# A change to a kernel

A Trainium2 kernel in raw Bass. Each change is traced through the code before it is run; then its result is given, and at the end why.

## The inputs

From the reference program:

~~~python
kernel_name = 'mk_gps_d2_gnn_r16_1d46fa'
~~~

The reference program's inputs, by name, type and shape:

~~~text
x: float32 [3125, 256]
src: int32 [100000]
dst: int32 [100000]
L0_gnn_W_ae: float32 [256, 512]
L0_gnn_b_ae: float32 [512]
L0_gnn_W1: float32 [512, 512]
L0_gnn_b1: float32 [512]
L0_gnn_W2: float32 [512, 256]
L0_gnn_b2: float32 [256]
L0_mix_Wq: float32 [256, 256]
L0_mix_Wkv: float32 [512, 256]
L0_mix_Wproj: float32 [256, 256]
L0_mix_bproj: float32 [256]
L0_ffn_W_gat: float32 [256, 16]
L0_ffn_att_src: float32 [4, 4]
L0_ffn_att_dst: float32 [4, 4]
L0_ffn_b_gat: float32 [16]
L0_ffn_ln_gamma: float32 [16]
L0_ffn_ln_beta: float32 [16]
L0_ffn_W1: float32 [4, 256, 512]
L0_ffn_b1: float32 [4, 512]
L0_ffn_W2: float32 [4, 512, 256]
L0_ffn_b2: float32 [4, 256]
L0_ffn_edge_index: int32 [2, 65536]
L1_gnn_W1: float32 [256, 256]
L1_gnn_W2: float32 [256, 256]
L1_mix_Wqkv: float32 [768, 256]
L1_mix_bqkv: float32 [768]
L1_mix_Wproj: float32 [256, 256]
L1_mix_bproj: float32 [256]
L1_mix_temperature: float32 [1, 8, 1, 1]
L1_ffn_Wr: float32 [256, 8]
L1_ffn_br: float32 [8]
L1_ffn_W1: float32 [8, 256, 256]
L1_ffn_b1: float32 [8, 256]
L1_ffn_g1: float32 [8, 256]
L1_ffn_be1: float32 [8, 256]
L1_ffn_m1: float32 [8, 256]
L1_ffn_v1: float32 [8, 256]
L1_ffn_W2: float32 [8, 256, 256]
L1_ffn_b2: float32 [8, 256]
L1_ffn_g2: float32 [8, 256]
L1_ffn_be2: float32 [8, 256]
L1_ffn_m2: float32 [8, 256]
L1_ffn_v2: float32 [8, 256]
L1_ffn_Wo: float32 [8, 256, 256]
L1_ffn_bo: float32 [8, 256]
~~~

## The kernel

This version passes the check below. Parts that the changes do not touch are left out, as marked.

~~~python
from contextlib import ExitStack, contextmanager
import concourse.bass as bass
from concourse import mybir
ALU = mybir.AluOpType
ACT = mybir.ActivationFunctionType
F32 = mybir.dt.float32
F32R = mybir.dt.float32r
BF16 = mybir.dt.bfloat16
FP16 = mybir.dt.float16
I32 = mybir.dt.int32
I16 = mybir.dt.int16
AX = mybir.AxisListType
RMAX = bass.bass_isa.ReduceOp.max
ds = bass.ds
N = 3125
C = 256
T = 25
P = N // T
G = 5
TG = T // G
# ... lines 21 to 27 left out
GW = T * 25
HEADS = 8
DH = C // HEADS
# ... lines 31 to 38 left out
SLOTS = 128
# ... lines 40 to 53 left out
ACCS = 20
# ... lines 55 to 57 left out
X = DH + 1
def graph_kernel(nc, a, out):
    with ExitStack() as top:
        part_sems = []
        def sem(name):
            part_sems.append(nc.alloc_semaphore(name=name))
            return part_sems[-1]
# ... lines 65 to 68 left out
        def keep(name, shape, dt=F32):
            return top.enter_context(nc.sbuf_tensor(name, shape, dt))
        def dram(name, shape, dt=F32):
            return nc.dram_tensor(name, shape, dt, kind="Internal").ap()
        ps = top.enter_context(nc.psum_tensor("ps", [128, 8, 512], F32))
# ... lines 74 to 86 left out
        ident = keep("ident", [128, 128])
# ... lines 88 to 156 left out
        with ExitStack() as phase:
            def s(name, shape, dt=F32):
                return phase.enter_context(nc.sbuf_tensor(name, shape, dt))
# ... lines 160 to 166 left out
            with ExitStack() as prep, nc.Block() as block:
                def q(name, shape, dt=F32):
                    return prep.enter_context(nc.sbuf_tensor(name, shape, dt))
# ... lines 170 to 201 left out
                made = sem("prep_made")
# ... lines 203 to 357 left out
            with ExitStack() as build, nc.Block() as block:
                def q(name, shape, dt=F32):
                    return build.enter_context(nc.sbuf_tensor(name, shape, dt))
# ... lines 361 to 382 left out
                SUM_BANK = (0, 2, 4, 0, 2)
# ... lines 384 to 397 left out
                def _(dve):
# ... lines 399 to 402 left out
                    with dve.Fori(0, T) as tile:
                        for k in range(TG):
                            group = tile * TG + k
                            first, runs, before, _ = ranges_of(mybir.EngineType.DVE, group)
                            with dve.Fori(0, runs) as i:
                                for j in range(RUN):
                                    chunk = nc.s_assert_within(
# ... lines 410 to 429 left out
                def _(pe):
                    pe.sem_inc(hot_used, RUN)
                    with pe.Fori(0, T) as tile:
                        for k in range(TG):
                            group = tile * TG + k
                            _, runs, before, _ = ranges_of(mybir.EngineType.PE, group)
                            sums = psflat[0:P + 1, SUM_BANK[k] * 512:SUM_BANK[k] * 512 + GW]
# ... lines 437 to 451 left out
                def _(act):
# ... lines 453 to 456 left out
                    with act.Fori(0, T) as tile:
                        for k in range(TG):
# ... lines 459 to 465 left out
                            nc.scalar.activation(counts[0:P + 1, k, :],
                                                 psflat[0:P + 1, SUM_BANK[k] * 512:SUM_BANK[k] * 512 + GW],
                                                 ACT.Copy).then_inc(group_out, 1)
# ... lines 469 to 481 left out
        with sorting, nc.Block() as block:
            def q(name, shape, dt=F32):
                return sorting.enter_context(nc.sbuf_tensor(name, shape, dt))
# ... lines 485 to 518 left out
            made = sem("places_made")
# ... lines 520 to 549 left out
            def _(pool):
                def iota(out, n):
                    nc.gpsimd.iota(out, [[1, n]], base=0, channel_multiplier=0,
                                   allow_small_or_imprecise_dtypes=True).then_inc(made, 1)
# ... lines 554 to 556 left out
                nc.gpsimd.memset(later4[:], 0.0).then_inc(made, 1)
                nc.gpsimd.memset(ones16[:], 1.0).then_inc(made, 1)
                nc.gpsimd.memset(minus1[:], -1.0).then_inc(made, 1)
                nc.gpsimd.memset(slot_hot[:, 0, :], 0.0).then_inc(made, 1)
                nc.gpsimd.memset(row_hot[:, 0, :], 0.0).then_inc(made, 1)
                nc.gpsimd.tensor_copy(ident16[:], ident[:]).then_inc(made, 1)
                pool.wait_ge(made, 9)
                nc.gpsimd.affine_select(out=later4[:], in_=later4[:], compare_op=ALU.is_ge, fill=-2.0, base=0,
                                        pattern=[[0, 4], [-1, 128]], channel_multiplier=1).then_inc(made, 1)
# ... lines 566 to 594 left out
            def _(pe):
# ... lines 596 to 603 left out
                pe.wait_ge(made, 10)
# ... lines 605 to 611 left out
                def match(piece, i, four):
# ... lines 613 to 615 left out
                    for c in range(4):
                        cols = slice((four * 4 + c) * 128, (four * 4 + c + 1) * 128)
# ... lines 618 to 620 left out
                def fetch(piece, i):
                    alone(pe, pos_made, piece + 1)
                    for c in range(PIECE):
                        out = ps[:, 4 + i, c * OWNX:(c + 1) * OWNX]
                        cols = slice(c * 128, (c + 1) * 128)
# ... lines 626 to 637 left out
                def route(piece, four):
                    for c in range(four * 4, four * 4 + 4):
                        alone(pe, routes_made, piece * PIECE + (c + 1))
                        for bank, b, e in ROW_BANKS:
                            last = nc.tensor.matmul(ps[:, bank, 0:e - b], slot_hot[:, c % RING, :],
                                                    row_hot[:, c % RING, b:e], start=False, stop=True,
                                                    skip_group_check=True)
# ... lines 645 to 647 left out
                for bank, b, e in ROW_BANKS:
                    last = nc.tensor.matmul(ps[:, bank, 0:e - b], slot_hot[:, 0, :], row_hot[:, 0, b:e], start=True, stop=True,
                                            skip_group_check=True)
# ... lines 651 to 682 left out
            def _(act):
                with act.Fori(0, PIECES // 2) as two:
                    for i in range(2):
                        piece = two * 2 + i
                        alone(act, counted, piece + 3)
                        nc.scalar.activation(chunk_counts[:, 0:OWN, ds(piece * PIECE, PIECE)],
                                             ps[:, 4 + i, 0:PIECE * OWN].rearrange("p (c d) -> p d c", d=OWN),
                                             ACT.Copy).then_inc(counts_out, 1)
                for f in range(OWN // FIVE):
                    act.wait_ge(scanned, f + 1)
                    nc.scalar.activation(upto_hi[:, f * FIVE:(f + 1) * FIVE, :].rearrange("p d c -> p (d c)"),
                                         upto[f % 2][:], ACT.Copy).then_inc(hi_out, 1)
# ... lines 695 to 703 left out
                nc.scalar.activation(list_codes, psflat[:, 6 * 512:6 * 512 + LISTROWS], ACT.Copy).then_inc(codes_out, 1)
                act.wait_ge(list_back, 1)
                whole = LISTROWS // 128
                nc.scalar.activation(list_turned[:, 0:whole, :].rearrange("p r s -> p (r s)"), psflat[:, 0:whole * 128],
                                     ACT.Copy).then_inc(list_back_out, 1)
                nc.scalar.activation(list_turned[0:LISTROWS % 128, whole, :], psflat[0:LISTROWS % 128, whole * 128:whole * 128 + 128],
                                     ACT.Copy).then_inc(list_back_out, 1)
            @block.vector
            def _(dve):
# ... lines 713 to 723 left out
                dve.wait_ge(made, 10)
# ... lines 725 to 833 left out
        class FoldedWeights:
# ... lines 835 to 871 left out
            def evict(self, act):
                for c in range(2):
                    act.wait_ge(self.turned, c + 1)
                    nc.scalar.activation(self.w_aeT[:, :, c * 128:(c + 1) * 128],
                                         ps[:, 5 + c, :].rearrange("p (k n) -> p k n", k=4),
                                         ACT.Copy).then_inc(self.turned_out, 1)
                for c in range(2):
                    act.wait_ge(self.folded, c + 1)
                    nc.scalar.activation(self.w[:, c, :], ps[:, 5 + c, :], ACT.Copy).then_inc(self.folded_out, 1)
                act.wait_ge(self.folded, 3)
                nc.scalar.activation(self.b[:], ps[0:1, 7, :], ACT.Copy).then_inc(self.folded_out, 1)
        def layer_norm(tag, xnT, parts=None, spill=False, pool_program=None, fold=None):
            with ExitStack() as phase, nc.Block() as block:
                def s(name, shape, dt=F32):
                    return phase.enter_context(nc.sbuf_tensor(f"{tag}_{name}", shape, dt))
# ... lines 887 to 946 left out
                def _(act):
# ... lines 948 to 952 left out
                    with act.Fori(0, G) as g:
                        for j in range(TG):
                            t = g * TG + j
                            alone(act, transposed, t + (TG + 1))
                            nc.scalar.activation(xnT[:, :, ds(t * P, P)],
                                                 ps[:, j, 0:2 * P].rearrange("p (c n) -> p c n", c=2),
                                                 ACT.Copy).then_inc(copied, 1)
# ... lines 960 to 970 left out
        def aggregate_feed(tag, phase, parts, given=()):
# ... lines 972 to 990 left out
            def pad(dve):
                for b in range(count):
                    nc.vector.memset(atb[b][:, N:], 0.0).then_inc(padded, 1)
# ... lines 994 to 1018 left out
        def aggregate_and_transpose(tag, parts, aggT, sT):
            width = C + 1
            with ExitStack() as phase, nc.Block() as block:
# ... lines 1022 to 1028 left out
                def _(pe):
                    def turn(g, j, t):
                        pe.wait_ge(copied, t + (TURN_AHEAD[j]))
                        pe.wait_ge(taken, t + (TG + 1))
                        bank = 5 + j % 2
# ... lines 1034 to 1036 left out
                        nc.tensor.transpose(ps[0:1, bank, 2 * P:3 * P], rowsb[:, j, C:C + 1],
                                            ident[0:P, 0:P]).then_inc(turned, 1)
                    tensor(pe, begin(pe), turn)
                @block.scalar
                def _(act):
                    act.sem_inc(taken, TG)
                    with act.Fori(0, G) as g:
                        for j in range(TG):
                            t = g * TG + j
                            alone(act, summed, t + (TG + 1))
                            nc.scalar.activation(rowsb[:, j, 0:width], ps[0:P, j, 0:width], ACT.Copy,
                                                 scale=dinv[:, ds(t, 1)]).then_inc(taken, 1)
                @block.vector
                def _(dve):
                    def copy_out(j, t):
                        bank = 5 + j % 2
# ... lines 1053 to 1055 left out
                        nc.vector.tensor_copy(sT[0:1, ds(t * P, P)], ps[0:1, bank, 2 * P:3 * P]).then_inc(copied, 1)
# ... lines 1057 to 1106 left out
        with ExitStack() as layer:
# ... lines 1108 to 1110 left out
            with ExitStack() as conv:
# ... lines 1112 to 1119 left out
                with ExitStack() as phase, nc.Block() as block:
                    def s(name, shape, dt=F32):
                        return phase.enter_context(nc.sbuf_tensor(name, shape, dt))
# ... lines 1123 to 1137 left out
                    def _(pe):
                        pe.wait_ge(landed, 32)
                        with pe.Fori(0, G) as g:
                            piece = 0
                            for first, n in HALVES:
                                for m in range(4):
                                    pe.wait_ge(piece_out, g * 8 + (piece + 1))
                                    o = ps[:, piece % 2, 0:n]
                                    cols = slice(m * 128, (m + 1) * 128)
# ... lines 1147 to 1220 left out
            with ExitStack() as mix:
# ... lines 1222 to 1225 left out
                with ExitStack() as phase, nc.Block() as block:
                    def s(name, shape, dt=F32):
                        return phase.enter_context(nc.sbuf_tensor(name, shape, dt))
# ... lines 1229 to 1295 left out
                    def _(act):
                        with act.Fori(0, G) as g:
                            piece = 0
                            for first, n in HALVES:
                                for m in range(2):
                                    act.wait_ge(q_done, g * 4 + (piece + 1))
                                    nc.scalar.activation(neg[:, piece, 0:n], ps[:, piece % 2, 0:n], ACT.Relu,
                                                         scale=-1.0).then_inc(q_step, 1)
                                    act.wait_ge(q_step, g * 8 + (2 * piece + 1))
                                    nc.scalar.activation(ex[:, piece, 0:n], neg[:, piece, 0:n], ACT.Exp,
                                                         scale=-1.0).then_inc(q_step, 1)
                                    piece += 1
                            for j in range(TG):
                                act.wait_ge(kv_done, g * TG + (j + 1))
                                nc.scalar.activation(kneg[:, j, :], ps[0:P, KV_BANK[j], 0:C], ACT.Relu,
                                                     scale=-1.0).then_inc(kv_step, 1)
                                nc.scalar.activation(vx[:, j, 0:C], ps[0:P, KV_BANK[j], C:2 * C],
                                                     ACT.Copy).then_inc(kv_step, 1)
                                act.wait_ge(kv_step, g * (3 * TG) + (3 * j + 1))
                                nc.scalar.activation(kex[:, j, :], kneg[:, j, :], ACT.Exp,
                                                     scale=-1.0).then_inc(kv_step, 1)
# ... lines 1317 to 1343 left out
                with ExitStack() as phase, nc.Block() as block:
                    def s(name, shape, dt=F32):
                        return phase.enter_context(nc.sbuf_tensor(name, shape, dt))
# ... lines 1347 to 1412 left out
        with ExitStack() as layer:
            xnT = layer.enter_context(nc.sbuf_tensor("xnT1", [128, 2, N], F32))
            layer_norm("ln1", xnT)
            with ExitStack() as phase, nc.Block() as block:
                def s(name, shape, dt=F32):
                    return phase.enter_context(nc.sbuf_tensor(name, shape, dt))
# ... lines 1419 to 1422 left out
                prod = s("gat_prod", [P, T, 16])
# ... lines 1424 to 1441 left out
                def _(pe):
                    pe.wait_ge(landed, 48)
                    with pe.Fori(0, G) as g:
# ... lines 1445 to 1451 left out
                        for j in range(TG):
                            alone(pe, turned_out, g * TG + (j + 1))
                            nc.tensor.transpose(ps[0:P, 2 + j, 0:16], hT[:, j * P:(j + 1) * P],
                                                ident[0:16, 0:16]).then_inc(turned, 1)
                @block.scalar
                def _(act):
                    act.sem_inc(piece_out, 2)
                    with act.Fori(0, G) as g:
                        for half, (first, n) in enumerate(HALVES):
                            act.wait_ge(piece_done, g * 2 + (half + 1))
                            nc.scalar.activation(hT[:, first:first + n], ps[0:16, half, 0:n],
                                                 ACT.Copy).then_inc(piece_out, 1)
# ... lines 1464 to 1481 left out
            with ExitStack() as routed:
                sums_got = routed.enter_context(nc.sbuf_tensor("sums_got", [128, OWN, ACCS], F32))
                with ExitStack() as phase, nc.Block() as block:
                    def s(name, shape, dt=F32):
                        return phase.enter_context(nc.sbuf_tensor(name, shape, dt))
# ... lines 1487 to 1509 left out
                    sums = s("gsums", [128, ACCS, SLOTS + 1])
# ... lines 1511 to 1602 left out
                    def _(pool):
# ... lines 1604 to 1616 left out
                        with pool.Fori(0, pairs) as i:
                            for q in range(2):
                                b = i * 2 + q
                                alone(pool, idx_ready, b + 1)
                                for j in range(SLOTS):
                                    pool.indirect_dma_start(
                                        out=fetched[:, q, j, :], out_offset=None, in_=node_table,
                                        in_offset=bass.IndirectOffsetOnAxis(ap=src_idx[:, q, j:j + 1], axis=0),
                                        bounds_check=N - 1, oob_is_err=False).then_inc(got, 16)
# ... lines 1626 to 1704 left out
                    def _(act):
# ... lines 1706 to 1714 left out
                        with act.Fori(0, EXPERTS0) as e:
                            with act.Fori(0, G) as g:
# ... lines 1717 to 1723 left out
                                for j in range(TG):
                                    alone(act, rows_stored[j], e * (16 * G) + g * 16 + 16)
                                    alone(act, rows_done, e * T + g * TG + (j + 1))
                                    nc.scalar.activation(rows_y[:, j, :], ps[0:P, 2 + j, 0:C],
                                                         ACT.Copy).then_inc(rows_out, 1)
# ... lines 1729 to 1733 left out
                with ExitStack() as own, nc.Block() as gates_block:
                    def q(name, shape, dt=F32):
                        return own.enter_context(nc.sbuf_tensor(name, shape, dt))
# ... lines 1737 to 1760 left out
                    def _(sp):
# ... lines 1762 to 1765 left out
                        sp.dma_start(gates_dram.rearrange("(p d) e -> p (d e)", d=OWN),
                                     own_gates[0:N // OWN, :, :].rearrange("p d e -> p (d e)")).then_inc(gates_out, 16)
# ... lines 1768 to 1854 left out
        with ExitStack() as layer:
# ... lines 1856 to 1859 left out
            with ExitStack() as conv:
                aggT = conv.enter_context(nc.sbuf_tensor("aggT1", [128, 2, N], F32))
                aggregate_parts_and_transpose("agg1a", parts, aggT)
                with ExitStack() as phase, nc.Block() as block:
                    def s(name, shape, dt=F32):
                        return phase.enter_context(nc.sbuf_tensor(name, shape, dt))
# ... lines 1866 to 1938 left out
            xnT = layer.enter_context(nc.sbuf_tensor("xnT2_again", [128, 2, N], F32))
            with ExitStack() as mix:
                HALF = DH // 2
                MAIN = HEADS * HALF * DH
                PRODUCTS = MAIN + HEADS * 2 * DH
                PAIR = 8 * X + 2 * X
                scores_kv = mix.enter_context(nc.sbuf_tensor("scores_kv", [128, HEADS // 2, PAIR], F32))
                def multiply(engine, phi, first, around, distances):
                    main = phi[:, 0:MAIN].rearrange("p (h d j) -> p h d j", h=HEADS, d=HALF)
                    rest = phi[:, MAIN:].rearrange("p (h s j) -> p h s j", h=HEADS, s=2)
                    for d in distances:
                        to = main[:, :, d, :] if d < HALF else rest[:, :, 0, :]
                        last = engine.tensor_tensor(to, first, around[:, :, d:d + DH], ALU.mult)
                    return last
                def copy_features(engine, phi, around):
                    rest = phi[:, MAIN:].rearrange("p (h s j) -> p h s j", h=HEADS, s=2)
                    return engine.tensor_copy(rest[:, :, 1, :], around[:, :, 0:DH])
                value_sum = mix.enter_context(nc.sbuf_tensor("value_sum", [P, HEADS * X], F32))
                QS = float(DH) ** 0.25
                with ExitStack() as phase, nc.Block() as block:
                    def s(name, shape, dt=F32):
                        return phase.enter_context(nc.sbuf_tensor(name, shape, dt))
# ... lines 1961 to 1968 left out
                    xc = s("xc1", [128, 2, NG])
                    sq = s("sq1", [P, 2 * C])
                    ss = s("ss1", [P, TG, 2 * HEADS])
                    nrm = s("nrm1", [P, TG, 2 * HEADS])
                    rn = s("rn1", [P, TG, 2 * HEADS])
# ... lines 1974 to 1981 stand in the diff
                    chunk_in = sem("mix1_chunk")
                    chunk_used = sem("mix1_chunk_used")
                    qkv_done = sem("mix1_qkv")
                    sq_ready = sem("mix1_sq")
                    ss_ready = sem("mix1_ss")
                    nrm_ready = sem("mix1_nrm")
                    v1_ready = sem("mix1_v1")
                    v1_summed = sem("mix1_v1_summed")
                    prod_ready = sem("mix1_prod")
# ... lines 1991 to 2000 stand in the diff
                    def _(sp):
                        load_all(sp, ((wqkv[:], weight(a["L1_mix_WqkvT"])), (bqkv[:], rows("L1_mix_bqkv", 3)),
                                      (temp[:], a["L1_mix_temperature"].rearrange("a h b c -> (a h b c)")
                                       .partition_broadcast(P))), landed)
                        for g in range(G):
                            sp.dma_start(xnT[:, :, g * NG:(g + 1) * NG], xn_spill[:, :, g * NG:(g + 1) * NG]
                                         ).then_inc(xn_landed, 16)
                            sp.wait_ge(xn_landed, 16 * (g + 1))
                    @block.gpsimd
                    def _(pool):
# ... lines 2011 to 2024 stand in the diff
                        with pool.Fori(0, G) as g:
                            alone(pool, chunk_used, g + 1)
                            alone(pool, xn_landed, g * 16 + 16)
                            nc.gpsimd.tensor_copy(xc[:], xnT[:, :, ds(g * NG, NG)]).then_inc(chunk_in, 1)
                            for j in range(TG):
                                alone(pool, v1_summed, g * TG + (j + TG))
                                alone(pool, v1_ready, g * TG + (j + 1))
                                nc.gpsimd.tensor_tensor(v1_sum[:], v1_sum[:], v1[:, j, :, :].rearrange("p h e -> p (h e)"),
                                                        ALU.add).then_inc(v1_summed, 1)
                                alone(pool, kn_ready, g * TG + (j + 1))
                                alone(pool, kv_done, g * TG + (j + 7 - PROD_BACK[j]))
                                k_t = kn[:, j % 3, :, :]
                                multiply(nc.gpsimd, prod[:, j % 3, :], k_t[:, :, 0:DH], k_t, range(POOL_DISTANCES))
                                copy_features(nc.gpsimd, prod[:, j % 3, :], k_t).then_inc(pool_prod_ready, 1)
# ... lines 2039 to 2060 stand in the diff
                            pe.wait_ge(pool_prod_ready, g * TG + 5)
                            add_sums(TG - 1)
                            pe.wait_ge(chunk_in, g + 1)
                            for j in range(TG):
                                t = g * TG + j
                                pe.wait_ge(prod_ready, t + (4 - BANK_BACK[j]))
                                for bank, cols in ((4 + j % 2 * 2, slice(0, 2 * C)), (5 + j % 2 * 2, slice(2 * C, 3 * C))):
                                    o = ps[0:P, bank, 0:cols.stop - cols.start]
                                    for c in range(2):
                                        nc.tensor.matmul(o, xc[:, c, j * P:(j + 1) * P], wqkv[:, c, cols],
                                                         start=(c == 0), stop=False)
                                    last = nc.tensor.matmul(o, parts_ones[:], bias_parts[:, cols], start=False, stop=True)
# ... lines 2073 to 2077 left out
                            alone(pe, qkv_done, g * TG + TG)
                            pe.sem_inc(chunk_used, 1)
                        pe.wait_ge(prod_ready, T + 3)
                        pe.wait_ge(pool_prod_ready, T + 5)
                        add_sums(TG - 1)
# ... lines 2083 to 2088 stand in the diff
                            for j in range(TG):
                                t = g * TG + j
                                act.wait_ge(qkv_done, t + 1)
                                nc.scalar.activation(sq[:], ps[0:P, 4 + j % 2 * 2, :], ACT.Square).then_inc(sq_ready, 1)
# ... lines 2093 to 2119 stand in the diff
                        for part in range(1, 3):
                            step(nc.vector.tensor_tensor(bqkv[:], bqkv[:], bias_part[:], ALU.subtract))
                            step(nc.vector.tensor_copy(bias_part[:], bqkv[:]))
                            last = nc.vector.scalar_tensor_tensor(bias_parts[:], bias_part[:], ident[0:3, part:part + 1],
                                                                  bias_parts[:], ALU.mult, ALU.add)
# ... lines 2125 to 2127 left out
                        step(nc.vector.memset(least[:, 0:HEADS], 1e-12 / QS))
                        step(nc.vector.memset(least[:, HEADS:], 1e-12))
                        step(nc.vector.tensor_scalar(factor[:, 0:HEADS], temp[:], QS, None, ALU.mult))
                        step(nc.vector.memset(factor[:, HEADS:], QS))
                        dve.sem_inc(prod_ready, 3)
                        with step.loop(G, 6 * TG) as g:
                            for j in range(TG):
                                t = g * TG + j
                                dve.wait_ge(sq_ready, t + 1)
                                nc.vector.tensor_reduce(ss[:, j, :], sq[:].rearrange("p (h d) -> p h d", d=DH),
                                                        AX.X, ALU.add).then_inc(ss_ready, 1)
# ... lines 2139 to 2143 left out
                                def by_head(v):
                                    return v.unsqueeze(2).to_broadcast([P, HEADS, DH])
# ... lines 2146 to 2150 left out
                                step(nc.vector.tensor_tensor(k_t[:, :, 0:DH], qk[:, 1, :, :], by_head(rn[:, j, HEADS:]),
                                                             ALU.mult))
                                step(nc.vector.tensor_copy(qk[:, 1, :, :], k_t[:, :, 0:DH]))
                                nc.vector.tensor_copy(k_t[:, :, DH:], k_t[:, :, 0:HALF]).then_inc(kn_ready, 1)
                                dve.wait_ge(kn_ready, t + 1)
                                dve.wait_ge(v1_ready, t + 1)
# ... lines 2157 to 2162 stand in the diff
                    q1 = s("q1", [P, TG, HEADS, DH + HALF])
                    phi = s("phi1", [P, 3, PRODUCTS])
                    phiT = s("phi_cols", [128, 3, 4, P])
                    y = s("y1", [P, TG, HEADS, X])
                    ry = s("ry1", [P, TG, HEADS])
                    nothing = s("nothing", [128, HEADS * X], BF16)
# ... lines 2169 to 2180 left out
                    def _(pool):
                        nc.gpsimd.memset(nothing[:], 0.0).then_inc(zeroed, 1)
                        pool.sem_inc(phi_ready, TG)
                        with pool.Fori(0, G) as g:
                            for j in range(TG):
# ... lines 2186 to 2188 left out
                                nc.gpsimd.tensor_copy(q1[:, j, :, 0:DH], q_t).then_inc(q_in, 1)
                                nc.gpsimd.tensor_copy(q1[:, j, :, DH:], q_t[:, :, 0:HALF]).then_inc(q_in, 1)
                    @block.tensor
                    def _(pe):
                        def turn(g, i):
                            j, four = divmod(i, FOURS)
# ... lines 2195 to 2197 left out
                            for k in range(4):
                                chunk = four * 4 + k
                                last = nc.tensor.transpose(ps[:, i % 3, k * P:(k + 1) * P],
                                                           phi[:, j % 3, chunk * 128:(chunk + 1) * 128], ident[0:P, 0:P])
                            last.then_inc(turned, 1)
                        def add(g, i):
                            j, four = divmod(i, FOURS)
                            if four == 0:
                                alone(pe, y_taken, g * TG + (j + TG + 1 - Y_BACK[j]))
                                nc.tensor.matmul(ps[0:P, 3 + j % 3, 0:HEADS * X], nothing[:, 0:P], nothing[:, 0:HEADS * X],
                                                 start=True, stop=True, skip_group_check=True)
                            alone(pe, phiT_out, g * (TG * FOURS) + (i + 4))
                            for k in range(4):
                                if four < HEADS:
                                    to = slice(four * X, (four + 1) * X)
                                    rhs = scores_kv[:, four // 2, (four % 2 * 4 + k) * X:(four % 2 * 4 + k + 1) * X]
                                else:
                                    to, rhs = slice(2 * k * X, (2 * k + 2) * X), scores_kv[:, k, 8 * X:PAIR]
                                last = nc.tensor.matmul(ps[0:P, 3 + j % 3, to], phiT[:, i % 3, k, :], rhs,
                                                        start=False, stop=True, skip_group_check=True)
# ... lines 2218 to 2229 left out
                    def _(act):
                        act.sem_inc(phiT_out, 3)
                        with act.Fori(0, G) as g:
                            for i in range(TG * FOURS):
                                alone(act, turned, g * (TG * FOURS) + (i + 1 + 5 * FOURS))
                                alone(act, used, g * (TG * FOURS) + (i + 1))
                                nc.scalar.activation(phiT[:, i % 3, :, :].rearrange("p k n -> p (k n)"),
                                                     ps[:, i % 3, 0:4 * P], ACT.Copy).then_inc(phiT_out, 1)
                    @block.vector
                    def _(dve):
                        step = Steps(dve, dve_step)
                        dve.sem_inc(y_taken, TG)
                        def products(g, j):
# ... lines 2243 to 2247 left out
                            step(nc.vector.tensor_copy(first, q1[:, j, :, 0:DH]))
                            multiply(nc.vector, phi[:, j % 3, :], first, q1[:, j, :, :], range(HALF + 1))
                            copy_features(nc.vector, phi[:, j % 3, :], q1[:, j, :, :]).then_inc(phi_ready, 1)
                        def results(g, j):
# ... lines 2252 to 2254 left out
                            nc.vector.tensor_tensor(yj, ps[0:P, 3 + j % 3, 0:HEADS * X], value_sum[:],
# ... lines 2256 to 2258 left out
                            nc.vector.tensor_tensor(u[:, ds(t, 1), 0:C].rearrange("p t (h d) -> p (t h) d", h=HEADS),
                                                    y[:, j, :, 1:X], ry[:, j, :].unsqueeze(2).to_broadcast([P, HEADS, DH]),
# ... lines 2261 to 2272 left out
                with ExitStack() as phase, nc.Block() as block:
                    def s(name, shape, dt=F32):
                        return phase.enter_context(nc.sbuf_tensor(name, shape, dt))
# ... lines 2276 to 2318 left out
                    def _(act):
                        act.sem_inc(attT_out, 2)
                        with act.Fori(0, G) as g:
                            for j in range(TG):
                                act.wait_ge(turned, g * TG + (j + TG + 1))
                                nc.scalar.activation(attT[:, j, :, :].rearrange("p c n -> p (c n)"), ps[:, j % 3, 0:2 * P],
                                                     ACT.Copy).then_inc(attT_out, 1)
# ... lines 2326 to 2339 left out
        with ExitStack() as layer:
            xnT = layer.enter_context(nc.sbuf_tensor("xnT3", [128, 2, N], F32))
            shares = layer.enter_context(nc.sbuf_tensor("shares", [P, T, EXPERTS1], F32))
            norm_scale = layer.enter_context(nc.sbuf_tensor("norm_scale", [128, 2, EXPERTS1, 2], F32))
            norm_shift = layer.enter_context(nc.sbuf_tensor("norm_shift", [128, 2, EXPERTS1, 2], F32))
            layer_norm("ln3", xnT)
            with ExitStack() as phase, nc.Block() as block:
                def s(name, shape, dt=F32):
                    return phase.enter_context(nc.sbuf_tensor(name, shape, dt))
# ... lines 2349 to 2376 left out
                def _(pe):
                    pe.wait_ge(landed, 16 * LOADS)
                    with pe.Fori(0, G) as g:
# ... lines 2380 to 2386 left out
                        for j in range(TG):
                            alone(pe, turned_out, g * TG + (j + 1))
                            nc.tensor.transpose(ps[0:P, 2 + j, 0:EXPERTS1], logitT[:, j * P:(j + 1) * P],
                                                ident[0:EXPERTS1, 0:EXPERTS1]).then_inc(turned, 1)
# ... lines 2391 to 2432 left out
            with ExitStack() as phase, nc.Block() as block:
                def s(name, shape, dt=F32):
                    return phase.enter_context(nc.sbuf_tensor(name, shape, dt))
# ... lines 2436 to 2496 left out
                def _(act):
                    act.sem_inc(piece_out, 2)
                    with act.Fori(0, EXPERTS1) as e:
                        with act.Fori(0, G) as g:
                            piece = 0
                            for stage, hT in enumerate((h1T, h2T)):
                                for first, n in HALVES:
                                    for m in range(2):
                                        alone(act, piece_done, e * (8 * G) + g * 8 + (piece + 1))
                                        nc.scalar.activation(hT[:, m, first:first + n], ps[:, piece % 2, 0:n], ACT.Relu,
                                                             scale=norm_scale[:, stage, ds(e, 1), m],
# ... lines 2508 to 2558 left out
~~~

## The check

Each version is built for the chip and then run in the instruction-level simulator with its race detector on. The run must end, and the outputs must be finite and agree with the reference within bounds. A version can fail by a data race, a semaphore race, a deadlock, NaN or inf, wrong values, a read of memory that it has not written, or a refusal by the build. The simulator fills memory that was never written with NaN and refuses most reads of bytes that still belong to an earlier tile.

## Change 1, to the kernel above

~~~diff
--- before.py
+++ after.py
@@ -1974,8 +1974,10 @@
                     kn = s("kn1", [P, 3, HEADS, DH + HALF])
                     v1 = s("v1", [P, TG, HEADS, X])
                     v1_sum = s("v1_sum", [P, HEADS * X])
+                    v_apart = s("v_apart", [P, TG, 3, 12 * X])
                     prod = s("prod1", [P, 3, PRODUCTS])
                     factors = s("factors1", [128, 3])
+                    kv_rows = prod[0:3 * X, 0, 0:4 * 512].rearrange("p (a n) -> p a n", a=4)
                     landed = sem("mix1_landed")
                     made = sem("mix1_made")
                     xn_landed = sem("mix1_xn")
@@ -1991,10 +1993,15 @@
                     kv_done = sem("mix1_kv")
                     dve_step = sem("mix1_dve")
                     value_done = sem("mix1_value")
+                    kv_rows_out = sem("mix1_kv_rows")
+                    kv_turned = sem("mix1_kv_turned")
                     bias_ready = sem("mix1_bias")
                     kn_ready = sem("mix1_kn")
                     pool_prod_ready = sem("mix1_pool_prod")
                     POOL_DISTANCES = 2
+                    def kv_of_head(h):
+                        return (scores_kv[:, h // 2, h % 2 * 4 * X:(h % 2 + 1) * 4 * X].rearrange("p (k e) -> p k e", e=X),
+                                ps[:, 4 + h // 3, 0:12 * X].rearrange("p (k b e) -> p k b e", k=4, e=X)[:, :, h % 3, :])
                     PROD_BACK = (2, 2, 5, 3, 3)
                     BANK_BACK = (1, 3, 2, 2, 2)
                     @block.sync
@@ -2011,14 +2018,19 @@
                         nc.gpsimd.memset(prod[:, 1, :], 0.0).then_inc(made, 1)
                         nc.gpsimd.memset(v1[:], 1.0).then_inc(made, 1)
                         nc.gpsimd.memset(v1_sum[:], 0.0).then_inc(made, 1)
+                        nc.gpsimd.memset(v_apart[:], 0.0).then_inc(made, 1)
+                        pool.wait_ge(made, 4)
+                        for j in range(TG):
+                            nc.gpsimd.memset(v_apart[:, j, :, :].rearrange("p a (b w) -> p a b w", w=4 * X)[:, :, :, 0:1],
+                                             1.0).then_inc(made, 1)
                         nc.gpsimd.memset(factors[:, 0:1], 1.0 / N).then_inc(made, 1)
                         nc.gpsimd.memset(factors[:, 1:3], 0.0).then_inc(made, 1)
-                        pool.wait_ge(made, 5)
+                        pool.wait_ge(made, 6 + TG)
                         for n, (col, group, factor) in enumerate(((0, 0, 0.5), (1, 0, 0.5), (1, 1, QS ** 2), (2, 2, 0.5),
                                                                   (2, 3, QS ** 2))):
                             nc.gpsimd.memset(factors[group * DH:(group + 1) * DH, col:col + 1],
                                              factor / N).then_inc(made, 1)
-                            pool.wait_ge(made, 6 + n)
+                            pool.wait_ge(made, 7 + TG + n)
                         pool.sem_inc(chunk_used, 1)
                         pool.sem_inc(v1_summed, TG)
                         pool.sem_inc(pool_prod_ready, 5)
@@ -2039,22 +2051,24 @@
                     @block.tensor
                     def _(pe):
                         def add_sums(j):
-                            for chunk in range(HEADS * 4):
-                                h, col = chunk // 4, chunk % 8 * X
-                                nc.tensor.matmul(ps[:, h // 2, col:col + X], prod[:, j % 3, chunk * 128:(chunk + 1) * 128],
-                                                 v1[:, j, h, :], start=False, stop=True, skip_group_check=True)
+                            for h in range(HEADS):
+                                a_, b_ = divmod(h, 3)
+                                nc.tensor.matmul(ps[0:3 * X, a_, 0:512], v_apart[:, j, a_, b_ * 3 * X:(b_ + 1) * 3 * X],
+                                                 prod[:, j % 3, h * 512:(h + 1) * 512], start=False, stop=True,
+                                                 skip_group_check=True)
                             for two in range(HEADS // 2):
                                 last = nc.tensor.matmul(
-                                    ps[:, two, 8 * X:10 * X], prod[:, j % 3, MAIN + two * 128:MAIN + (two + 1) * 128],
+                                    ps[0:2 * X, 3, two * 128:(two + 1) * 128],
                                     v1[:, j, 2 * two:2 * two + 2, :].rearrange("p h e -> p (h e)"),
+                                    prod[:, j % 3, MAIN + two * 128:MAIN + (two + 1) * 128],
                                     start=False, stop=True, skip_group_check=True)
                             last.then_inc(kv_done, 1)
                         pe.wait_ge(landed, 48)
-                        pe.wait_ge(made, 10)
+                        pe.wait_ge(made, 11 + TG)
                         pe.wait_ge(bias_ready, 1)
                         pe.sem_inc(kv_done, 5)
-                        for two in range(HEADS // 2):
-                            nc.tensor.matmul(ps[:, two, 0:PAIR], prod[:, 1, 0:128], prod[:, 1, 0:PAIR],
+                        for bank in range(4):
+                            nc.tensor.matmul(ps[0:3 * X, bank, :], prod[:, 1, 0:3 * X], prod[:, 1, 0:512],
                                              start=True, stop=True, skip_group_check=True)
                         with pe.Fori(0, G) as g:
                             pe.wait_ge(prod_ready, g * TG + 3)
@@ -2083,6 +2097,13 @@
                         pe.wait_ge(v1_summed, T + TG)
                         nc.tensor.matmul(ps[0:P, 7, 0:HEADS * X], ones[0:P, 0:P], v1_sum[:], start=True,
                                          stop=True).then_inc(value_done, 1)
+                        pe.wait_ge(kv_rows_out, 4)
+                        for bank, many in enumerate((3, 3, 3, 2)):
+                            for k in range(4):
+                                last = nc.tensor.transpose(
+                                    ps[:, (4, 5, 6, 0)[bank], k * many * X:(k + 1) * many * X],
+                                    kv_rows[0:many * X, bank, k * 128:(k + 1) * 128], ident[0:many * X, 0:many * X])
+                            last.then_inc(kv_turned, 1)
                     @block.scalar
                     def _(act):
                         with act.Fori(0, G) as g:
@@ -2093,27 +2114,39 @@
                                 act.wait_ge(v1_summed, t + 1)
                                 nc.scalar.activation(v1[:, j, :, 1:X],
                                                      ps[0:P, 5 + j % 2 * 2, 0:C].rearrange("p (h e) -> p h e", h=HEADS),
-                                                     ACT.Copy).then_inc(v1_ready, 1)
+                                                     ACT.Copy)
+                                for heads, groups in ((slice(0, 6), slice(0, 2)), (slice(6, HEADS), slice(2, 3))):
+                                    two = (heads.stop - heads.start) // (groups.stop - groups.start)
+                                    last = nc.scalar.activation(
+                                        v_apart[:, j, groups, :].rearrange("p a (b w) -> p a b w", w=4 * X)[:, :, 0:two, 1:X],
+                                        ps[0:P, 5 + j % 2 * 2, heads.start * DH:heads.stop * DH].rearrange(
+                                            "p (a b e) -> p a b e", b=two, e=DH), ACT.Copy)
+                                last.then_inc(v1_ready, 1)
                                 act.wait_ge(ss_ready, t + 1)
                                 nc.scalar.activation(nrm[:, j, :], ss[:, j, :], ACT.Sqrt).then_inc(nrm_ready, 1)
                         act.wait_ge(kv_done, T + 6)
                         act.wait_ge(value_done, 1)
-                        act.wait_ge(made, 10)
+                        act.wait_ge(made, 11 + TG)
+                        for bank, many in enumerate((3, 3, 3, 2)):
+                            nc.scalar.activation(kv_rows[0:many * X, bank, :], ps[0:many * X, bank, :],
+                                                 ACT.Copy).then_inc(kv_rows_out, 1)
+                        nc.scalar.activation(value_sum[:], ps[0:P, 7, 0:HEADS * X], ACT.Copy, scale=QS ** 4 / N)
+                        for h in range(HEADS):
+                            if h % 3 == 0:
+                                act.wait_ge(kv_turned, h // 3 + 1)
+                            to, sums = kv_of_head(h)
+                            nc.scalar.activation(to[:, 0, :], sums[:, 0, :], ACT.Copy, scale=factors[:, 0:1])
+                        act.wait_ge(kv_turned, 4)
                         for two in range(HEADS // 2):
-                            to = scores_kv[:, two, 0:8 * X].rearrange("p (h k e) -> p h k e", h=2, k=4)
-                            sums = ps[:, two, 0:8 * X].rearrange("p (h k e) -> p h k e", h=2, k=4)
-                            nc.scalar.activation(to[:, :, 0, :], sums[:, :, 0, :], ACT.Copy, scale=factors[:, 0:1])
-                            nc.scalar.activation(to[:, :, 1:4, :], sums[:, :, 1:4, :], ACT.Copy, scale=1.0 / N)
                             for h in range(2):
-                                cols = slice((8 + h) * X, (9 + h) * X)
-                                nc.scalar.activation(scores_kv[:, two, cols], ps[:, two, cols], ACT.Copy,
+                                nc.scalar.activation(scores_kv[:, two, (8 + h) * X:(9 + h) * X],
+                                                     ps[:, 0, (2 * two + h) * X:(2 * two + h + 1) * X], ACT.Copy,
                                                      scale=factors[:, 1 + h:2 + h])
-                        nc.scalar.activation(value_sum[:], ps[0:P, 7, 0:HEADS * X], ACT.Copy, scale=QS ** 4 / N)
                     @block.vector
                     def _(dve):
                         step = Steps(dve, dve_step)
                         dve.wait_ge(landed, 48)
-                        dve.wait_ge(made, 10)
+                        dve.wait_ge(made, 11 + TG)
                         step(nc.vector.memset(parts_ones[:], 1.0))
                         step(nc.vector.tensor_copy(bias_part[:], bqkv[:]))
                         step(nc.vector.tensor_scalar(bias_parts[:], bias_part[:], ident[0:3, 0:1], None, ALU.mult))
@@ -2157,6 +2190,11 @@
                                 dve.wait_ge(kv_done, t + (7 - PROD_BACK[j]))
                                 multiply(nc.vector, prod[:, j % 3, :], qk[:, 1, :, :], k_t,
                                          range(POOL_DISTANCES, HALF + 1)).then_inc(prod_ready, 1)
+                        for h in range(HEADS):
+                            if h % 3 == 0:
+                                dve.wait_ge(kv_turned, h // 3 + 1)
+                            to, sums = kv_of_head(h)
+                            nc.vector.tensor_scalar(to[:, 1:4, :], sums[:, 1:4, :], 1.0 / N, None, ALU.mult)
                 with ExitStack() as phase, nc.Block() as block:
                     def s(name, shape, dt=F32):
                         return phase.enter_context(nc.sbuf_tensor(name, shape, dt))
~~~

### Trace

1. The diff, hunk by hunk.
 - Buffers: `v_apart` [P, 5, 3, 12*X] is added, and `kv_rows` is a view of `prod` slot 0, partitions 0..98, columns 0..2047.
 - Semaphores `kv_rows_out` and `kv_turned`, and helper `kv_of_head`.
 - Pool: one memset of `v_apart`, five memsets of ones columns, new `made` counts.
 - PE `add_sums`: operands swapped, outputs in banks 0..3, partitions 0..98 or 0..65; zeroing matmuls changed; four groups of transposes at the tail.
 - ACT: two more copies per tile into `v_apart`; the tail copies banks 0..3 to `kv_rows`, then scales out of banks 4, 5, 6, 0.
 - DVE: a tail of eight `tensor_scalar` from banks 4..6 into `scores_kv`.

2. Constants: N=3125, T=25, P=125, C=256, HEADS=8, DH=32, X=33, HALF=16. MAIN = 8*16*32 = 4096, PRODUCTS = 4096+512 = 4608, PAIR = 330. `v_apart` row: 5*3*396*4 = 23760 bytes. `prod` is 3*4608*4 = 55296. Does SBUF hold it? Visible residents: `xnT` 2*3125*4 = 25000, `scores_kv` 4*330*4 = 5280, `value_sum` 1056, `xc` 5000, `sq` 2048, `v1` 5280, `v1_sum` 1056, `kn` 3*8*48*4 = 4608, `wqkv` about 6144. With `prod` and `v_apart` that is about 134500. Outer residents such as `u` (25600 at least) and others stand in left-out lines. The total cannot be formed; about 208 KiB is usable, so room is plausible.

3. `made` on the pool. The first printed memset is preceded by left-out context? The hunk begins at line 2014 and the first diff context is `prod[:, 1, :]`, `v1`, `v1_sum`; the old count of five is these three plus two factors. New: 3 + 1 (`v_apart`) = 4, wait 4. Then 5 ones memsets = 9, factors 2 = 11 = 6+TG. The loop n=0..4 waits 12..16 = 7+TG+n. Final 16 = 11+TG, what PE, ACT and DVE await. The lines 2011 to 2013 hold no extra increment, since the old total 5 closes. Overlap of `v_apart` zero and ones is ordered by the wait at 4.

4. Ones positions. `[:, j, :, :].rearrange("p a (b w) -> p a b w", w=132)` gives a=3, b=3, column 0 of each 132. Within group a, block b's weights are `b*99:(b+1)*99`. Block b must hold head b's 33 values at offset b*33 in its 99: absolute b*99+b*33 = b*132. So stride 132 from 0 gives 0, 132, 264; last end 264+33 = 297 = 3*99. But is the split of 396 by 132 exact? Yes, 3 blocks. Group 2 block 2 gets ones too, but no head 8 reads it: h=7 gives a=2, b=1. For h=6, columns 0..98: value at 0..32, rest zero. For h=7, 99..197: value at 132..164, that is offset 33..65. Column 198 upward unused. Do the 1s at 264 fall in another head's range? Block 1 is 99..197, so no.

5. ACT copies into `v_apart`. First: heads 0..5, groups 0..1, two = 6/2 = 3; output [P, 2, 3, 32], input 192 columns as (a=2, b=3, e=32). Second: heads 6..7, group 2, two = 2; output [P,1,2,32], input (a=1,b=2,e=32). Four dims including the partition, legal. Source bank 5+j%2*2 is the V bank, as for `v1`.

6. Ordering of V copies. `last.then_inc(v1_ready, 1)` sits on the third copy; the first (`v1`) copy loses its own increment and the second has none. Does a reader of `v1` waiting for `v1_ready` see the first as done? The PSUM page states ScalarE queues are strict FIFO, and completion in order on one engine follows; the activations run one after another, and a later one's increment on completion covers earlier ones. The kernel uses this form already: the copy `q_t`/`last` style on PE, DVE `multiply` returns only `last`, with `.then_inc` on the last of several. The old tail's `scores_kv` activations had none. Closed as to the engine's own order.

7. Re-use of `v_apart[:, j]` by the next group. ACT writes slot j of group g+1 when t' = t+5. The wait before is `v1_summed >= t'+1` with 5 initial: pool has summed tile t'-5 = t. That guards the pool's read of `v1`; what guards PE's read of tile t? `qkv_done >= t'+1` is on the PE. `add_sums(j-1..)` for tile t is issued before the PE's qkv of tile t+5: `pe.wait_ge(prod_ready...)`, `add_sums(TG-1)` at the top of g adds the last tile of the former group, and 2073 to 2077 hold the adds inside the group. For j=4: top of g, `add_sums(4)` reads slot 4 of group g-1, then qkv of tiles of g follow. MATMULs complete in program order, so qkv_done of tile t' implies add_sums of tile t is done. `v1` slot j relies on the same edge, with the same read by `rest` matmuls. On the first trip, g=0, `add_sums(4)` runs with `prod[:, 1]` (j%3 = 1) zero and `v_apart[:,4]` zero/ones: finite, adds zero. It waits on `made`, and ACT's write to slot 4 at t=4 follows qkv_done of t=4. Good.

8. `add_sums` operands. out [99, 512] in bank a_, lhsT [P, 99], rhs [P, 512]: K=125, M=99, N=512 fp32, one full bank. Head h, chunk columns h*512..: `main` is (h d j) with d*j = 512, consistent. Output rows b*33+e and columns d*32+j. Heads 0-2 bank 0, 3-5 bank 1, 6-7 bank 2. All three heads accumulate onto the whole 99 rows: zeros outside their block, but columns 0..511 are shared: row block b receives only head b. Correct. Could zero times something be NaN? `prod` is finite. Rest: [66,128] in bank 3, lhsT `v1` pair [P,66], rhs 128 columns. Rows for two: (h, e) of heads 2two, 2two+1; columns (h s j): 128 = 2 heads*2*32. Cross terms remain, as in the old form masked by factors.

9. Zeroing: `prod[:, 1, 0:99]` by `prod[:, 1, 0:512]`, K=128 though other matmuls use P; `prod` is [P,...] so 125 rows. start=True over 99 partitions, quadrants 0..3, whole bank. Sets all bits; later start=False accumulates. In banks 2's rows 66..98 for h=6,7 add zeros. Bank 3 partitions 0..65 written, 66..98 stay zero. Later reads `ps[0:many*X]` with 66 for bank 3.

10. Prior bank use. Banks 0..3 hold sums for the full run; qkv uses 4..7. Value matmul writes bank 7 at tail. Previously PAIR columns of banks 0..3; nothing else used them.

11. `kv_rows` in `prod` slot 0 is [99, 2048] with 4*512 = 2048 <= 4608. Who still uses slot 0? j%3=0 is j=0 and j=3. ACT waits `kv_done >= T+6`: initial 5 plus the first dummy add_sums (1) plus 25 real = 31 = T+6. So all add_sums are complete and all reads of `prod` are done. Writers of slot 0 (pool, DVE) precede those through `prod_ready` and `pool_prod_ready` on PE. Transitive order holds. `prod[0:3*X...]` start partition 0.

12. Tail PE: waits `kv_rows_out >= 4`, ACT's four copies, which need `kv_done` and `value_done`; the latter is incremented before PE's wait. No cycle. Transposes: in `kv_rows[0:99, bank, 128 cols]` to [128, 99] with identity 99x99. Banks 4,5,6 get 4*99 = 396 columns, bank 0 gets 4*66 = 264. Bank 0's rewrite: ACT has copied bank 0 first and all four are awaited. Banks 4..6: last qkv readers there are ACT's and DVE's. PE writes bank 4 at tail: tile t=24, j=4 uses 4,5; tile 23 uses 6,7. Reads of those by ACT (sq, v) precede `kv_rows_out` in ACT's order. DVE's reads of q/k precede its `prod_ready` for the last tile, awaited by PE at `T+3`. Closed.

13. Bank conflicts at the tail. `kv_turned` 1 means bank 4 done; ACT and DVE each read bank 4 then: ACT `sums[:, 0, :]`, DVE `sums[:, 1:4, :]`, both of `ps[:, 4 + h//3]`, the same bank and all four quadrants. Are they ordered? ACT waits `kv_turned` only; DVE waits `kv_turned` only. No semaphore lies between them. The PSUM page states that two different engines on one bank x quadrant raise a collision, ScalarE read with VectorE read included. So for h=0..2, ACT reads bank 4 while DVE reads bank 4 at once.

14. Could timing or order separate them? Both are released by `kv_turned >= 1`; ACT may first be finishing `value_sum` from bank 7, yet neither waits on the other. Does the race detector count two reads? The kernel's own care in other places: in the passing loop, ACT reads `ps[..., 4 + j%2*2, :]` for Square and increments `sq_ready`, and DVE waits for that before reducing `sq` and then reading q and k of that bank; V lies in another bank. That keeps ACT and DVE apart in each bank within a tile. The added tail lacks such an edge.

15. Remaining maps. Transposed bank column order: k*many*X + b*X + e. `kv_of_head` uses `0:12*X` split (k 4, b 3, e 33): many=3, fine for banks 4 and 5. Bank 6 for heads 6, 7: h//3=2, many 3, rows 66..98 zeros, finite. `scores_kv` target h%2*132 matches the later `(four%2*4+k)*X`. Rest columns (2*two+h)*X in bank 0: transposed chunk k=two has 66 columns at k*66, head h at +33. Matches. ACT and DVE write disjoint `scores_kv` columns. `tensor_scalar` from PSUM into SBUF is legal.

16. Weighing. Values, counts, slots and the space close as far as printed. The unordered read of banks 4, 5 and 6 by ScalarE and VectorE after one `kv_turned` is a bank conflict on nearly any schedule. The doubt is whether the check flags two reads; the bank rule does. Forecast: a data race, on bank 4 first.

Verdict before the run: it fails with a data race (chance of passing: 27 in 100).

### Result

The version failed with a data race.

~~~text
PsumBankConflict: PSUM bank conflict (core 0): Activation READ(ps) and the earlier DVE READ(ps) both use PSUM bank 4, partitions 0-31, and nothing orders them: the earlier instruction is DVE instruction #5762 and engine Activation is only synchronized with DVE instructions through #5759.
Prior Instruction I-13390 : DVE TensorScalarPtr out=[dt.float32@scores_kv_set+363:[[1320, 128], [1, 99]]] in=[dt.float32@ps_set+2213:[[4096, 128], [99, 3], [1, 33]], 0.00032] op0=AluOpType.mult reverse0=False op1=AluOpType.bypass reverse1=False apply_transpose=False is_tensor_scalar_addr=False is_scalar_tensor_tensor=False is_tensor_tensor_scan=False negate_second_output=False 
Current Instruction I-13046 : ACT Activation wait:S[mix1_kv_turned]>=1 out=[dt.float32@scores_kv_set:[[1320, 128], [1, 33]]] in=[dt.float32@ps_set+2048:[[4096, 128], [1, 33]], 0, dt.float32@factors1_set:[[3, 128], [1, 1]], 0] func=ActivationFunctionType.Copy 
~~~

## Trying a fix

Step 13 found this fault. The message's Activation I-13046, released by `mix1_kv_turned` >= 1, and DVE I-13390 (#5762) are its two unordered reads of bank 4; Activation knows DVE only through #5759. Banks 5 and 6 need the missing edge too. Counting ACT's scaled heads on `kv_rows_out` supplies it.

~~~diff
--- before.py
+++ after.py
@@ -2136,5 +2136,6 @@
                                 act.wait_ge(kv_turned, h // 3 + 1)
                             to, sums = kv_of_head(h)
-                            nc.scalar.activation(to[:, 0, :], sums[:, 0, :], ACT.Copy, scale=factors[:, 0:1])
+                            nc.scalar.activation(to[:, 0, :], sums[:, 0, :], ACT.Copy,
+                                                 scale=factors[:, 0:1]).then_inc(kv_rows_out, 1)
                         act.wait_ge(kv_turned, 4)
                         for two in range(HEADS // 2):
@@ -2194,4 +2195,5 @@
                             if h % 3 == 0:
                                 dve.wait_ge(kv_turned, h // 3 + 1)
+                                dve.wait_ge(kv_rows_out, 4 + min(h + 3, HEADS))
                             to, sums = kv_of_head(h)
                             nc.vector.tensor_scalar(to[:, 1:4, :], sums[:, 1:4, :], 1.0 / N, None, ALU.mult)
~~~

ACT raises `kv_rows_out` from 4 to 12, and DVE awaits 7, 10 and 12, so it enters banks 4, 5 and 6 only after ACT's last read there. ACT never waits for DVE, so no cycle forms. The extra increments follow the four that PE counts, so they do not race with its wait. No semaphore or buffer is added. What remains is a hidden fault in left-out lines or in the new values. Chance of passing: 85 in 100.

The patched version passed the check.

The run confirms the patched version under the check. It was not run on a chip, and the run does not test the waits for banks 5 and 6 alone. The patch cures the fault: per bank, DVE reads only after ACT's last read. It gives up the overlap of the two engines within a bank and keeps the split of work. "ACT never waits for DVE" is false of the loop, where ACT waits on `ss_ready`; the tail has no such wait.

## Why change 1 failed

The rule is the PSUM page's: two different engines must not access one bank and quadrant at once, ScalarE read with VectorE read included, and disjoint columns do not help. Before the change, ACT alone read these sums in the tail, so no order was needed.

A chip could give wrong values too: the page measures colliding readers as mostly getting wrong data, with fewer wrong elements for smaller reads.

The trace in hindsight. The forecast before the run was right. Step 13 decided it, and the message settles step 16's doubt "whether the check flags two reads". Banks 5 and 6 had the same conflict by the code, though the message does not name them.

Step 3 is false in "The hunk begins at line 2014": its header gives line 2011 of the old file. Lines 2011 to 2013 are the three memsets that the step counts, so its totals stand. Step 6 is false in "the copy `q_t`/`last` style on PE": the `q_t` copies are on gpsimd and each has its own `.then_inc(q_in, 1)`. Step 9 is false in "K=128": `prod` has P = 125 partitions, as the same sentence goes on to say.

Steps 7 and 11 rest on left-out lines for the `add_sums` calls inside the group, and steps 12 and 14 for the DVE's reads of q and k. The trace named no second fault, and the patched version showed none in the check.

To carry over. When a change splits the reading of one PSUM result between ScalarE and VectorE, check that no bank and quadrant is read by both without a wait between them, even where both only read and their columns are disjoint.
